# A change to a kernel

A Trainium2 kernel in raw Bass. Each change is traced through the code before it is run; then its result is given, and at the end why.

## The inputs

From the reference program:

~~~python
kernel_name = 'mk_cond_seq_d2_seqx_r8_a44a9b'
~~~

The reference program's inputs, by name, type and shape:

~~~text
x: float32 [16, 128, 128]
cond_1024: float32 [16, 128]
mask_BxS_bk1: bool [16, 128]
L0_cond_norm1_w: float32 [128]
L0_cond_film1_w: float32 [128, 256]
L0_cond_film1_b: float32 [256]
L0_cond_q_w: float32 [128, 128]
L0_cond_q_b: float32 [128]
L0_cond_k_w: float32 [128, 128]
L0_cond_k_b: float32 [128]
L0_cond_v_w: float32 [128, 128]
L0_cond_v_b: float32 [128]
L0_cond_proj_w: float32 [128, 128]
L0_cond_proj_b: float32 [128]
L0_cond_norm2_w: float32 [128]
L0_cond_film2_w: float32 [128, 256]
L0_cond_film2_b: float32 [256]
L0_cond_mlp_w1: float32 [128, 512]
L0_cond_mlp_b1: float32 [512]
L0_cond_mlp_w2: float32 [512, 128]
L0_cond_mlp_b2: float32 [128]
L1_cond_qkv_w: float32 [384, 128]
L1_cond_qkv_b: float32 [384]
L1_cond_proj_w: float32 [128, 128]
L1_cond_proj_b: float32 [128]
L1_cond_fc1_w: float32 [512, 128]
L1_cond_fc1_b: float32 [512]
L1_cond_fc2_w: float32 [128, 512]
L1_cond_fc2_b: float32 [128]
L1_cond_ada_w: float32 [768, 128]
L1_cond_ada_b: float32 [768]
~~~

## The kernel

This version passes the check below. Parts that the changes do not touch are left out, as marked.

~~~python
from contextlib import ExitStack
import concourse.bass as bass
from concourse import mybir
F32 = mybir.dt.float32
F32R = mybir.dt.float32r
BF16 = mybir.dt.bfloat16
I32 = mybir.dt.int32
ALU = mybir.AluOpType
ACT = mybir.ActivationFunctionType
AX = mybir.AxisListType
B, N, C = 16, 128, 128
H, HD = 16, 8
F = 4 * C
FC = F // C
G = 4
EPS = 1e-6
MASKED = -1e9
MASK_ROW, MAX_ROW = 1, 2
TILE, STEP = 32, 4
LEAD = 7
S_BANK = (0, 1, 0, 4)
T_BANK = (2, 5, 2, 3)
UP_BANK = (5, 2, 3, 0, 1) + (4, 2, 3, 0, 1) * 3
DOWN_BANK = (5, 7)
_W = [("cond", B), ("film1", 2 * C), ("film2", 2 * C), ("cols0", 16), ("qt", C), ("kt", C), ("vt", C),
      ("proj", C), ("x_end", 0), ("mlp1", F), ("mlp2", F), ("m_end", 0), ("ada", 6 * C),
      ("cols1", 16), ("q1", C), ("k1", C), ("v1", C), ("proj1", C), ("fc1", F), ("fc2", F)]
W_AT, _n = {}, 0
for _name, _size in _W:
    W_AT[_name] = _n
    _n += _size
W_ALL = _n
_R = [("proj_b", C), ("mlp_b2", C), ("proj1_b", C), ("fc2_b", C), ("gate_b", 2 * C)]
# ... lines 34 to 37 left out
R_ALL = _n
def build(nc, x, weights, rows, mask, gates, out):
    with ExitStack() as ctx:
        def sb(name, shape, dt=F32):
            return ctx.enter_context(nc.sbuf_tensor(name, shape, dt))
        def sem(name):
            return ctx.enter_context(nc.semaphore(name))
        W = sb("W", [128, W_ALL])
        R = sb("R", [128, R_ALL])
        xs = sb("xs", [N, B, C])
        xb = sb("xb", [N, B, C])
        agg = sb("agg", [N, G, 2])
        mean = sb("mean", [N, 2, B])
        rstd = sb("rstd", [N, 4, B])
        var_eps = sb("var_eps", [N, 4, B])
        mean_sq = sb("mean_sq", [N, G])
        bn = sb("bn", [N, G, 6])
        bn_c = sb("bn_c", [N, 2, 6])
        square_sum = sb("square_sum", [N, G])
        stat = sb("stat", [N, B, 2])
        half = sb("half", [N, B])
        ident = sb("ident", [128, 128])
        xn = [sb(f"xn{u}", [N, G, C]) for u in range(2)]
        hT = [sb(f"hT{u}", [C, G, N]) for u in range(2)]
        scale = sb("scale", [C, 4, B])
        shift = sb("shift", [C, 4, B])
        shared = sb("shared", [128, 8, G, N])
        qT, p0 = ([shared[:, n + u] for u in range(2)] for n in (0, 6))
        flat = shared.rearrange("p a g n -> p (a g n)")
        v0 = [flat[:, 1024 + 520 * u:1024 + 520 * u + 516].rearrange("p (g c) -> p g c", g=G) for u in range(2)]
        folded = flat[:, 2064:2064 + 2 * C + 3]
        wvp, key_row, key_mat, query_key, query_bias = (folded[:, a:b] for a, b in (
# ... lines 70 to 76 left out
        bias_a = sb("bias_a", [N, C])
        bcol = sb("bcol", [C, N])
# ... lines 79 to 88 left out
        gtmp = sb("gtmp", [N, G, C])
# ... lines 90 to 93 left out
        aug_rows = nc.dram_tensor("aug_rows", (3, B, N), F32, kind="Internal").ap()
# ... lines 95 to 110 left out
        ps = ctx.enter_context(nc.psum_tensor("ps", [128, 8, 512], F32))
        def bank(i):
            return ps[:, i, :].rearrange("p (g n) -> p g n", g=G)
        def w(name, size=C, at=0):
            a = W_AT[name] + at
            return W[:, a:a + size]
        def row(name, size=C, at=0):
            a = R_AT[name] + at
            return R[:, a:a + size]
        def col(name, j):
            return w(name, 1, j)
        COL = {"q_b": 0, "k_b": 1, "v_b": 2, "n1": 3, "n2": 4, "film1": 5, "film2": 7, "mlp_b1": 9}
        COL1 = {"ada": 0, "v_b": 6, "fc1": 7, "q_b": 11, "k_b": 12}
        names = """x_in0 x_in1 x_in2 x_in3 w_film w_attn0 w_ada w_mlp0 w_block1 rows_in mask_in mask_rin gate_out gate_in y_out
            ident_ok half_ok spare_ok stats_ok fold_mm fold_ok qcol_ok a_xa a_true a_sq a_ms a_xd a_hd film_mm film_one film_ok silu_e silu_one silu_ok
            ada_mm ada_ok gate_ok  wvp_mm wvp_ok bias_ok bcol_ok pbias_ok zero_ok pad_zero aug_ok aug_out aug_in maskb_ok c_vinit
            a_pow a_xn a_xb a_T a_h a_Q a_K a_V a_qT a_kT a_v a_S a_max a_exp a_PT a_pT a_PV a_rden a_res
            b_pow b_xn b_xb b_T b_h b_M1 b_gelu b_M2 b_res
            c_pow c_xb c_gp c_xc c_Tx c_h c_Q c_K c_V c_q c_k c_v c_qs c_ks c_vh
            c_S c_max c_NT c_nm c_nms0 c_nms1 c_T c_exp c_PV c_oT c_T2 c_rden c_on c_T3 c_onT c_pr c_at c_ga c_res c_st
            d_var d_pow d_xn d_xb d_T d_h d_M1 d_gelu d_M2 d_gm d_gp d_res d_w2""".split()
        s = {n: sem(n) for n in names}
        PER_GROUP = 2 * G + 2
        def stats_end(k, g):
            n = G * k + g
            return PER_GROUP * (n if n else 1)
        K_BANK = (7, 6, 6, 6)
        V_BANK = (4, 6, 6, 6)
        block = ctx.enter_context(nc.Block())
        @block.sync
        def _(sp):
            for g in range(2):
                sp.dma_start(xs[:, G * g:G * g + G], x[:, G * g:G * g + G]).then_inc(s[f"x_in{g}"], 16)
            for n, (a, b) in enumerate((("qt", "x_end"), ("ada", "q1"), ("mlp1", "m_end"), ("q1", None))):
                a, b = W_AT[a], W_AT[b] if b else W_ALL
                sp.dma_start(W[:, a:b], weights[:, a:b]).then_inc(s[("w_attn0", "w_ada", "w_mlp0", "w_block1")[n]], 16)
                if n == 0:
                    for g in range(2, 4):
                        sp.dma_start(xs[:, G * g:G * g + G], x[:, G * g:G * g + G]).then_inc(s[f"x_in{g}"], 16)
            sp.dma_start(mask_i, mask.rearrange("b n -> (b n)").partition_broadcast(128)).then_inc(s["mask_in"], 16)
            zeros = gate[:, B // 2:B].rearrange("n b g c -> n (b g c)")
            sp.wait_ge(s["zero_ok"], 1)
            for to in (q_pad, k_pad):
                sp.dma_start(to[:].rearrange("p t b n -> p t (b n)"), zeros.unsqueeze(1).broadcast_to((128, 4, B * N)))\
                    .then_inc(s["pad_zero"], 16)
            for to in vx:
                sp.dma_start(to[:].rearrange("n b z -> n (b z)"), zeros).then_inc(s["pad_zero"], 16)
            sp.wait_ge(s["pad_zero"], 64)
            sp.wait_ge(s["aug_ok"], 3)
            sp.dma_start(aug_rows.rearrange("k b n -> b k n"), aug[:]).then_inc(s["aug_out"], 16)
            sp.wait_ge(s["aug_out"], 16)
            for k, (to, at) in enumerate(((q_pad, MASK_ROW), (k_pad, MASK_ROW), (k_pad, MAX_ROW))):
                sp.dma_start(to[at:128:TILE].rearrange("r t b n -> r t (b n)"),
                             aug_rows[k].rearrange("b n -> (b n)").partition_broadcast(4).unsqueeze(1)
                             .broadcast_to((4, 4, B * N))).then_inc(s["aug_in"], 16)
            sp.wait_ge(s["gate_ok"], 1)
            sp.dma_start(gates, gate_rows[:].rearrange("b g c -> b (g c)")).then_inc(s["gate_out"], 16)
            sp.wait_ge(s["gate_out"], 16)
            sp.wait_ge(s["maskb_ok"], 1)
            sp.dma_start(gate[:], gates.rearrange("b f -> (b f)").partition_broadcast(128)).then_inc(s["gate_in"], 16)
            def spread(to, of, g, signal):
                sp.dma_start(to[0:128:STEP, :, G * g:G * g + G], of[:]).then_inc(s[signal], 16)
            def spread_q(g):
                sp.wait_ge(s["c_q"], g + 1)
                spread(q_pad, q_sb, g, "c_qs")
            def spread_k(g):
                sp.wait_ge(s["c_k"], g + 1)
                spread(k_pad, k_sb, g, "c_ks")
            def shift(b):
                sp.wait_ge(s["c_nm"], b + 1)
                sp.dma_start(q_pad[MAX_ROW:128:TILE, :, b], nmT[b % 2][:]).then_inc(s["c_nms" + "01"[b % 2]], 16)
            spread_q(0)
            spread_k(0)
            for b in range(B):
                if b and b % G == 0 and b // G + 1 < B // G:
                    spread_q(b // G + 1)
                if b % G == 1 and b // G + 1 < B // G:
                    spread_k(b // G + 1)
                shift(b)
                if b == 0:
                    spread_q(1)
            for n, (b, size) in enumerate(((0, G), (G, G), (2 * G, G), (3 * G, 2), (B - 2, 1), (B - 1, 1))):
                sp.wait_ge(s["d_res"], n + 1)
                sp.dma_start(out[:, b:b + size], xs[:, b:b + size]).then_inc(s["y_out"], 16)
            sp.wait_ge(s["y_out"], 6 * 16)
        @block.tensor
        def _(pe):
            mm = nc.tensor.matmul
            def transposes(dst, src, signal):
                for j in range(G):
                    ins = nc.tensor.transpose(dst[:, j], src[:, j], ident[:])
                ins.then_inc(signal, 1)
            def warm(n):
                for _ in range(n):
                    mm(ps[:, 3, 0:N], ident[:], ident[:], start=True, stop=True, skip_group_check=True)
            def a_first_norm():
                for j in range(G):
                    if j == 0:
                        pe.wait_ge(s["a_xn"], 1)
                    elif j == 2:
                        pe.wait_ge(s["a_xd"], 1)
                    ins = nc.tensor.transpose(bank(0 if j < 2 else 4)[:, j], xn[0][:, j], ident[:])
                ins.then_inc(s["a_T"], 1)
            def a_norm(g):
                pe.wait_ge(s["a_xn"], g + 1)
                transposes(bank(0), xn[g % 2], s["a_T"])
            def a_query(g):
                pe.wait_ge(s["a_h"], g + 1)
                pe.wait_ge(s["a_hd"], 1)
                pe.wait_ge(s["fold_ok"], 1)
                if g:
                    pe.wait_ge(s["a_qT"], g)
                mm(ps[:, 1, :], key_mat, hT[g % 2][:], start=True, stop=True).then_inc(s["a_Q"], 1)
            def a_value(g):
                pe.wait_ge(s["wvp_ok"], 1)
                if g:
                    pe.wait_ge(s["a_v"], g)
                for j in range(G):
                    to = ps[:, 3, 129 * j:129 * j + 129] if j < 3 else ps[:, 2, 0:129]
                    ins = mm(to, hT[g % 2][:, j], wvp, start=True, stop=True, skip_group_check=True)
                ins.then_inc(s["a_V"], 1)
            def a_scores(g):
                u = g % 2
                pe.wait_ge(s["a_qT"], g + 1)
                for j in range(G):
                    ins = mm(bank(4 + 3 * u)[:, j], qT[u][:, j], hT[u][:, j], start=True, stop=True, skip_group_check=True)
                ins.then_inc(s["a_S"], 1)
                pe.wait_ge(s["a_v"], g + 1)
            def a_turn(g):
                pe.wait_ge(s["a_exp"], G * (g + 1))
                transposes(bank(5), p0[g % 2], s["a_PT"])
            def a_weighted(g):
                pe.wait_ge(s["a_pT"], g + 1)
                if g:
                    pe.wait_ge(s["a_res"], G * g)
                for j in range(G):
                    ins = mm(bank(6)[:, j], pT0[g % 2][:, j], v0[g % 2][:, j, 0:C], start=True, stop=True, skip_group_check=True)
                ins.then_inc(s["a_PV"], 1)
            def m_norm(p, g, t_bank):
                pe.wait_ge(s[p + "xn"], g + 1)
                if g:
                    pe.wait_ge(s[p + "h"], g)
                transposes(bank(t_bank), xn[g % 2], s[p + "T"])
            def b_up(g, fs=range(FC)):
                for f in fs:
                    if f == 0:
                        pe.wait_ge(s["b_h"], g + 1)
                    if g:
                        pe.wait_ge(s["b_gelu"], FC * (g - 1) + f + 1)
                    mm(ps[:, f, :], w("mlp1", C, C * f), hT[g % 2][:], start=True, stop=True).then_inc(s["b_M1"], 1)
            def b_down(g, js=range(G)):
                pe.wait_ge(s["b_gelu"], FC * (g + 1))
# ... lines 263 to 289 left out
            def d_last(j, o_bank):
                pe.wait_ge(s["d_w2"], j - 1)
                for f in range(FC):
                    ins = mm(bank(o_bank)[:, j], hid[1][:, f, j], hc[j % 2][:, f], start=(f == 0), stop=(f == FC - 1),
                             skip_group_check=True)
                ins.then_inc(s["d_M2"], 1)
            def turn_x(b):
                pe.wait_ge(s["c_xc"], b + 1)
                if b < LEAD + 1:
                    dst = ps[:, 6, N * (b % G):N * (b % G) + N]
                else:
                    dst = ps[:, 7, 2 * N:3 * N]
                nc.tensor.transpose(dst, xc[b % 4][:], ident[:]).then_inc(s["c_Tx"], 1)
            def project_q(g):
                pe.wait_ge(s["c_h"], G * (g + 1))
                mm(ps[:, 6, :], w("q1"), hc[g % 2][:], start=True, stop=True).then_inc(s["c_Q"], 1)
            def project_k(g):
                mm(ps[:, K_BANK[g], :], w("k1"), hc[g % 2][:], start=True, stop=True).then_inc(s["c_K"], 1)
            def project_v(g):
                for j in range(G):
                    ins = mm(bank(V_BANK[g])[:, j], hc[g % 2][:, j], w("v1"), start=True, stop=True,
                             skip_group_check=True)
                ins.then_inc(s["c_V"], 1)
            def second_value(half):
                if half:
                    pe.wait_ge(s["c_vh"], 1)
                for j in (2 * half, 2 * half + 1):
                    mm(ps[:, 7, N * (j % 2):N * (j % 2) + N], hc[1][:, j], w("v1"), start=True, stop=True,
                       skip_group_check=True)
            def heads(held, moved, b, r, t, to):
                some = slice(TILE * r, TILE * r + TILE)
                return mm(bank(to)[:, t], held[some, t, b], moved[some, t, b], start=True, stop=True, skip_group_check=True)
            def score(b, r, t, to):
                return heads(q_pad, k_pad, b, r, t, to)
            def score_t(b, r, t, to):
                return heads(k_pad, q_pad, b, r, t, to)
            def whole_scores(b):
                for t in range(4):
                    for r in range(4):
                        ins = score(b, r, t, r)
                        if t == 3 and r % 2:
                            ins.then_inc(s["c_S"], 1)
            def whole_scores_t(b):
                for t in range(4):
                    for r in range(4):
                        ins = score_t(b, r, t, r)
                        if t == 3 and r > 1:
                            ins.then_inc(s["c_T"], 1)
# ... lines 338 to 346 left out
            def shifted(b):
                pe.wait_ge(s["c_nms" + "01"[b % 2]], 16 * (b // 2 + 1))
# ... lines 349 to 357 left out
            def second_slot(b):
                if b == 2:
                    pe.wait_ge(s["c_v"], 1)
                    pe.wait_ge(s["b_res"], 4)
                pe.wait_ge(s["c_max"], 4 * b + 1)
                pe.wait_ge(s["c_exp"], 4 * (b - 2) + 1)
                slot(b, 1)
            def turn_maxima(b):
                pe.wait_ge(s["c_max"], 4 * b + 4)
                nc.tensor.transpose(ps[0:16, 6 if b else 7, 3 * N:4 * N], nm[b % 2][:], ident[:]).then_inc(s["c_NT"], 1)
# ... lines 368 to 376 left out
            def back_a(b):
                pe.wait_ge(s["c_oT"], 2 * b + 2)
                if b:
                    pe.wait_ge(s["c_on"], b)
                for e in range(2):
                    ins = nc.tensor.transpose(ps[:, 6, 128 * e:128 * e + 128], oT[b % 2][:, e], ident[:])
                ins.then_inc(s["c_T2"], 1)
            def back_b(b):
                pe.wait_ge(s["c_on"], b + 1)
                if b > 1:
                    pe.wait_ge(s["c_at"], b - 1)
                nc.tensor.transpose(ps[:, 7, N:2 * N], on[b % 2][:].rearrange("n h d -> n (h d)"), ident[:]).then_inc(s["c_T3"], 1)
            def back_c(b):
                pe.wait_ge(s["c_onT"], b + 1)
                mm(ps[:, 7, 0:C], onT[b % 2][:], w("proj1"), start=True, stop=True).then_inc(s["c_pr"], 1)
            def between(b):
                g = b - 1
# ... lines 394 to 420 left out
            def project(b):
                g = b // G + 1
                if g < B // G and b % G < 3 and b != 2:
# ... lines 424 to 427 left out
                    (project_q, project_k, project_v)[b % G](g)
            pe.wait_ge(s["ident_ok"], 2)
            warm(10)
            pe.wait_ge(s["w_film"], 16)
            for j in range(4):
                ins = mm(ps[:, 7, B * j:B * j + B], w(("film1", "film2")[j // 2], C, C * (j % 2)), w("cond", B),
                         start=(j == 0), stop=True, skip_group_check=True)
            ins.then_inc(s["film_mm"], 1)
            warm(6)
            pe.wait_ge(s["w_attn0"], 16)
            pe.wait_ge(s["qcol_ok"], 1)
            at = 2 * N
            for lhs, rhs, size in ((w("qt"), col("cols0", COL["k_b"]), 1), (w("qt"), w("kt"), C),
                                   (w("kt"), col("cols0", COL["q_b"]), 1), (qcol[:], col("cols0", COL["k_b"]), 1)):
                ins = mm(ps[:, 6, at:at + size], lhs, rhs, start=True, stop=True, skip_group_check=True)
                at += size
            ins.then_inc(s["fold_mm"], 1)
            a_first_norm()
            mm(ps[:, 5, 0:C], w("vt"), w("proj"), start=True, stop=True, skip_group_check=True).then_inc(s["wvp_mm"], 1)
            pe.wait_ge(s["bcol_ok"], 1)
            mm(ps[:, 7, 0:C], bcol[:], w("proj"), start=True, stop=True, skip_group_check=True).then_inc(s["wvp_mm"], 1)
            a_query(0)
            pe.wait_ge(s["a_xa"], 1)
            a_norm(1)
            a_value(0)
            a_scores(0)
            for g in range(3):
                a_query(g + 1)
                a_value(g + 1)
                if g < 2:
                    a_norm(g + 2)
                if g == 0:
                    pe.wait_ge(s["bias_ok"], 1)
                a_turn(g)
                if g == 2:
                    m_norm("b_", 0, 4)
                a_scores(g + 1)
                a_weighted(g)
            pe.wait_ge(s["w_mlp0"], 16)
            b_up(0)
            a_turn(3)
            m_norm("b_", 1, 4)
            a_weighted(3)
            pe.wait_ge(s["w_ada"], 16)
            pe.wait_ge(s["silu_ok"], 1)
            for n, j in enumerate((1, 4, 0, 3)):
                ins = mm(ps[:, 7, B * n:B * n + B], w("ada", C, C * j), silu[:], start=(n == 0), stop=True,
                         skip_group_check=True)
            for n, j in enumerate((2, 5)):
                mm(ps[0:B, 7, C * n + C:C * n + 2 * C], silu[:], w("ada", C, C * j), start=False, stop=True,
                   skip_group_check=True)
            pe.wait_ge(s["w_block1"], 16)
            pe.wait_ge(s["bcol_ok"], 2)
            mm(ps[:, 7, 3 * C:4 * C], bcol1[:], w("proj1"), start=False, stop=True, skip_group_check=True)\
# ... lines 482 to 572 left out
            d_down(1, 7)
            for f in range(FC):
                d_up(3, f)
            d_down(2, 5)
            d_down(3, 7, range(2))
            pe.wait_ge(s["d_h"], 4)
            d_last(2, 6)
            d_last(3, 2)
        @block.scalar
        def _(act):
            a = nc.scalar.activation
            act.dma_start(W[:, 0:W_AT["qt"]], weights[:, 0:W_AT["qt"]]).then_inc(s["w_film"], 16)
            act.dma_start(R[:, :], rows.partition_broadcast(128)).then_inc(s["rows_in"], 16)
            act.dma_start(mask_ri[:], mask).then_inc(s["mask_rin"], 16)
            act.wait_ge(s["w_film"], 16)
            a(cond_e[:], w("cond", B), ACT.Exp, scale=-1.0).then_inc(s["silu_e"], 1)
            def affine(p, g, k, src, js=range(G)):
                act.wait_ge(s[p + "T"], g + 1)
                for j in js:
                    b = G * g + j
                    ins = a(hT[g % 2][:, j], src[:, j], ACT.Identity, bias=shift[:, k, b:b + 1],
                            scale=scale[:, k, b:b + 1])
                ins.then_inc(s[p + "h"], 1)
            def a_q(g):
                act.wait_ge(s["a_Q"], g + 1)
                a(qT[g % 2], bank(1), ACT.Identity, bias=query_key).then_inc(s["a_qT"], 1)
            def a_v(g):
                act.wait_ge(s["a_V"], g + 1)
                a(v0[g % 2][:, 0:3], ps[:, 3, 0:387].rearrange("n (b c) -> n b c", b=3), ACT.Copy)
                a(v0[g % 2][:, 3], ps[:, 2, 0:129], ACT.Copy).then_inc(s["a_v"], 1)
            def a_exp(g):
                u = g % 2
                act.wait_ge(s["a_true"], 2 * g + 2)
                for j in range(G):
                    a(p0[u][:, j], bank(4 + 3 * u)[:, j], ACT.Exp, bias=emax[:, u, j:j + 1],
                      accum_out=aden[:, u, j:j + 1]).then_inc(s["a_exp"], 1)
            act.wait_ge(s["x_in1"], 16)
            for j in range(G):
                a(gtmp[:, j], xs[:, G + j], ACT.Square, accum_out=square_sum[:, j:j + 1]).then_inc(s["a_sq"], 1)
            act.wait_ge(s["fold_mm"], 1)
            a(folded[:, C:2 * C + 3], ps[:, 6, 2 * N:3 * N + 3], ACT.Copy, scale=C ** -0.5).then_inc(s["fold_ok"], 1)
            act.wait_ge(s["film_ok"], 2)
            affine("a_", 0, 0, bank(0), range(2))
            act.wait_ge(s["wvp_mm"], 1)
            a(wvp[:, 0:C], ps[:, 5, 0:C], ACT.Copy).then_inc(s["wvp_ok"], 1)
            act.wait_ge(s["a_pow"], 2)
            for j in range(2, G):
                ins = a(xn[1][:, j], xs[:, G + j], ACT.Copy, scale=rstd[:, 0, G + j:G + j + 1])
            ins.then_inc(s["a_xa"], 1)
            a_q(0)
            affine("a_", 1, 0, bank(0))
            a_v(0)
            a_exp(0)
            for g in range(1, 4):
                a_q(g)
# ... lines 628 to 633 left out
            def b_gelus(g, fs=range(FC)):
                for f in fs:
                    act.wait_ge(s["b_M1"], FC * g + f + 1)
                    if g > 1:
                        act.wait_ge(s["b_M2"], g - 1)
                    a(hid[g % 2][:, f], bank(f), ACT.Gelu, bias=col("cols0", COL["mlp_b1"] + f)).then_inc(s["b_gelu"], 1)
# ... lines 640 to 646 left out
            def front_h(b):
                act.wait_ge(s["c_Tx"], {0: G, G: LEAD + 1}.get(b, b + 1))
                act.wait_ge(s["ada_ok"], 1)
                src = ps[:, 6, N * (b % G):N * (b % G) + N] if b < LEAD + 1 else ps[:, 7, 2 * N:3 * N]
                a(hc[b // G % 2][:, b % G], src, ACT.Identity, bias=shift[:, 2, b:b + 1],
                  scale=scale[:, 2, b:b + 1]).then_inc(s["c_h"], 1)
            def front_k(g):
                act.wait_ge(s["c_K"], g + 1)
                if g:
                    act.wait_ge(s["c_ks"], 16 * g)
                a(k_sb[:], bank(K_BANK[g]), ACT.Identity, bias=col("cols1", COL1["k_b"])).then_inc(s["c_k"], 1)
            def second_v(half):
                v = ps[:, 7, 0:2 * N].rearrange("n (a k d) -> n a k d", k=2, d=HD)
                slots = vx[1][:].rearrange("n b (a z) -> n (b a) z", z=64)[:, 16 * half:16 * half + 16]
                for k in range(2):
                    ins = a(slots[:, :, 48 * k:48 * k + HD], v[:, :, k], ACT.Copy)
                ins.then_inc(s["c_v" if half else "c_vh"], 1)
            def front_v(g):
                act.wait_ge(s["c_V"], g + 1 if g < 2 else g)
                v = ps[:, V_BANK[g], :].rearrange("n (a k d) -> n a k d", k=2, d=HD)
                slots = vx[g % 2][:].rearrange("n b (a z) -> n (b a) z", z=64)
                for k in range(2):
                    ins = a(slots[:, :, 48 * k:48 * k + HD], v[:, :, k], ACT.Copy)
                ins.then_inc(s["c_v"], 1)
            def weights_of(b, r, of):
                act.wait_ge(s["c_T"], 2 * b + (1 if b < B - 2 and r > 1 or r == 2 else 2))
                a(pT[b % 2][:, r], bank(of), ACT.Exp, scale=HD ** -0.5).then_inc(s["c_exp"], 1)
            def turned_o(b):
                act.wait_ge(s["c_T3"], b + 1)
                if b:
                    act.wait_ge(s["c_pr"], b)
                else:
                    act.wait_ge(s["c_Tx"], LEAD + 6)
                a(onT[b % 2][:], ps[:, 7, N:2 * N], ACT.Copy).then_inc(s["c_onT"], 1)
            def back_o(b):
                act.wait_ge(s["c_PV"], b + 1)
                for e in range(2):
                    a(oT[b % 2][:, e], ps[:, 7, N * e:N * e + N], ACT.Copy).then_inc(s["c_oT"], 1)
            def projected(b):
                act.wait_ge(s["c_pr"], b + 1)
                if b > 1:
                    act.wait_ge(s["c_ga"], b - 1)
                a(attn[b % 2][:], ps[:, 7, 0:C], ACT.Copy).then_inc(s["c_at"], 1)
# ... lines 690 to 710 left out
            def d_gelu(g, f):
                n = FC * g + f
                act.wait_ge(s["d_M1"], n + 1)
                if g > 1:
                    act.wait_ge(s["d_M2"], (g - 1) * 2)
                a(hid[g % 2][:, f], bank(UP_BANK[n]), ACT.Gelu_apprx_tanh, bias=col("cols1", COL1["fc1"] + f))\
                    .then_inc(s["d_gelu"], 1)
# ... lines 718 to 723 left out
            for b in range(G, 2 * G):
                front_h(b)
            act.wait_ge(s["spare_ok"], 1)
            a(spare[:], spare[:], ACT.Exp)
            for b in range(1, B):
# ... lines 729 to 731 left out
            def last_exps(b):
                for r in (2, 3, 0, 1):
                    weights_of(b, r, r)
# ... lines 735 to 756 left out
        def _(dve):
            v = nc.vector
            v.memset(half[:], -0.5).then_inc(s["half_ok"], 1)
            v.memset(spare[:], 0.0).then_inc(s["spare_ok"], 1)
            def statistics(k, g):
                ok = s["stats_ok"]
                base = stats_end(k, g) - PER_GROUP
                if base:
                    dve.wait_ge(ok, base)
                for j in range(G):
                    v.bn_stats(bn[:, j], xs[:, G * g + j]).then_inc(ok, 1)
                for j in range(G):
                    dve.wait_ge(ok, base + j + 1)
                    v.bn_aggr(agg[:, j], bn[:, j]).then_inc(ok, 1)
                ve = var_eps[:, k, G * g:G * g + G]
                dve.wait_ge(ok, base + 2 * G)
                if k < 2:
                    v.tensor_tensor(mean_sq[:], agg[:, :, 0], agg[:, :, 0], ALU.mult).then_inc(ok, 1)
                    dve.wait_ge(ok, base + 2 * G + 1)
                    v.scalar_tensor_tensor(out=ve, in0=agg[:, :, 1], scalar=EPS, in1=mean_sq[:], op0=ALU.add, op1=ALU.add)\
                        .then_inc(ok, 1)
                else:
                    v.tensor_copy(mean[:, 0, G * g:G * g + G], agg[:, :, 0]).then_inc(ok, 1)
                    v.tensor_scalar(ve, agg[:, :, 1], EPS, None, ALU.add).then_inc(ok, 1)
            def d_norm(g):
                dve.wait_ge(s["d_pow"], g + 1)
                if g > 1:
                    dve.wait_ge(s["d_T"], g - 1)
                for j in range(G):
                    b = G * g + j
                    ins = v.tensor_scalar(xn[g % 2][:, j], xs[:, b], stat[:, b, 0:1], rstd[:, 3, b:b + 1],
                                          ALU.subtract, ALU.mult)
                ins.then_inc(s["d_xn"], 1)
            dve.wait_ge(s["x_in0"], 16)
            statistics(0, 0)
            dve.wait_ge(s["film_mm"], 1)
            for k, c in enumerate(("film1", "film2")):
                v.tensor_scalar(scale[:, k, :], ps[:, 7, 2 * B * k:2 * B * k + B], col("cols0", COL[c]), 1.0,
                                ALU.add, ALU.add).then_inc(s["film_one"], 1)
                v.tensor_scalar(shift[:, k, :], ps[:, 7, 2 * B * k + B:2 * B * k + 2 * B],
                                col("cols0", COL[c] + 1), None, ALU.add).then_inc(s["film_one"], 1)
            dve.wait_ge(s["film_one"], 4)
            for k, n in enumerate(("n1", "n2")):
                v.tensor_scalar(scale[:, k, :], scale[:, k, :], col("cols0", COL[n]), None, ALU.mult)\
                    .then_inc(s["film_ok"], 1)
            dve.wait_ge(s["a_pow"], 1)
            for j in range(2, G):
                ins = v.tensor_scalar(xn[0][:, j], xs[:, j], rstd[:, 0, j:j + 1], None, ALU.mult)
            ins.then_inc(s["a_xd"], 1)
            dve.wait_ge(s["silu_e"], 1)
            v.tensor_scalar(cond_s[:], cond_e[:], 1.0, None, ALU.add).then_inc(s["silu_one"], 1)
            dve.wait_ge(s["silu_one"], 1)
            v.reciprocal(cond_r[:], cond_s[:]).then_inc(s["silu_one"], 1)
            dve.wait_ge(s["silu_one"], 2)
            v.tensor_tensor(silu[:], w("cond", B), cond_r[:], ALU.mult).then_inc(s["silu_ok"], 1)
            dve.wait_ge(s["a_T"], 1)
            dve.wait_ge(s["film_ok"], 2)
            for j in range(2, G):
                ins = v.tensor_scalar(hT[0][:, j], bank(4)[:, j], scale[:, 0, j:j + 1], shift[:, 0, j:j + 1],
                                      ALU.mult, ALU.add)
            ins.then_inc(s["a_hd"], 1)
            dve.wait_ge(s["wvp_mm"], 2)
            dve.wait_ge(s["rows_in"], 16)
            v.tensor_tensor(bias_a[:], ps[:, 7, 0:C], row("proj_b"), ALU.add).then_inc(s["bias_ok"], 1)
            dve.wait_ge(s["x_in2"], 16)
            statistics(0, 2)
            def a_max(g):
                u = g % 2
                dve.wait_ge(s["a_S"], g + 1)
                v.tensor_reduce(amax[:, u, :], bank(4 + 3 * u), AX.X, ALU.max, negate=True).then_inc(s["a_max"], 1)
                dve.wait_ge(s["a_max"], g + 1)
                dve.wait_ge(s["a_v"], g + 1)
                row_term = v0[u][:, :, C]
                v.scalar_tensor_tensor(out=amax[:, u, :], in0=amax[:, u, :], scalar=query_bias, in1=row_term,
                                       op0=ALU.subtract, op1=ALU.subtract).then_inc(s["a_true"], 1)
                dve.wait_ge(s["a_true"], 2 * g + 1)
                v.scalar_tensor_tensor(out=emax[:, u, :], in0=amax[:, u, :], scalar=query_bias, in1=row_term,
                                       op0=ALU.add, op1=ALU.add).then_inc(s["a_true"], 1)
            def a_turn(g):
                dve.wait_ge(s["a_PT"], g + 1)
                v.tensor_copy(pT0[g % 2][:], bank(5)).then_inc(s["a_pT"], 1)
            def a_residual(g):
# ... lines 839 to 844 left out
                for j in range(G):
                    b = G * g + j
                    v.scalar_tensor_tensor(out=xs[:, b], in0=bank(6)[:, j], scalar=arden[:, u, j:j + 1], in1=xb[:, b],
                                           op0=ALU.mult, op1=ALU.add).then_inc(s["a_res"], 1)
            dve.wait_ge(s["x_in3"], 16)
            statistics(0, 3)
# ... lines 851 to 862 left out
            def b_residual(g):
                b = G * g
                dve.wait_ge(s["b_M2"], g + 1)
                dve.wait_ge(s["b_xb"], g + 1)
                v.tensor_tensor(xs[:, b:b + G], bank(5), xb[:, b:b + G], ALU.add).then_inc(s["b_res"], 1)
                dve.wait_ge(s["b_res"], g + 1)
            def d_residual(g, j, n):
# ... lines 870 to 872 left out
                o = bank(DOWN_BANK[g % 2])[:, rows]
                v.tensor_tensor(gmul[g % 2][:, rows], o, gate[:, b:b + n, 1, :], ALU.mult).then_inc(s["d_gm"], 1)
                dve.wait_ge(s["d_gm"], g + 1 + j // 2)
                dve.wait_ge(s["d_xb"], g + 1)
                v.tensor_tensor(xs[:, b:b + n], gmul[g % 2][:, rows], xb[:, b:b + n], ALU.add).then_inc(s["d_res"], 1)
            dve.wait_ge(s["ada_mm"], 1)
            for n, j in enumerate((1, 4, 0, 3)):
# ... lines 880 to 883 left out
            v.tensor_tensor(gate_rows[:].rearrange("b g c -> b (g c)"), ps[0:B, 7, C:3 * C], row("gate_b", 2 * C)[0:B, :],
                            ALU.add).then_inc(s["gate_ok"], 1)
            v.tensor_tensor(pbias1[:], ps[:, 7, 3 * C:4 * C], row("proj1_b"), ALU.add).then_inc(s["pbias_ok"], 1)
            b_residual(0)
            statistics(2, 0)
            def front_q(g):
                dve.wait_ge(s["c_Q"], g + 1)
                dve.wait_ge(s["maskb_ok"], 1)
                if g:
                    dve.wait_ge(s["c_qs"], 16 * g)
                v.scalar_tensor_tensor(out=q_sb[:], in0=bank(6), scalar=col("cols1", COL1["q_b"]),
                                       in1=mask_b[:, G * g:G * g + G], op0=ALU.add, op1=ALU.mult).then_inc(s["c_q"], 1)
            def maximum(b, r, of):
                dve.wait_ge(s["c_S"], 2 * b + 1 + r // 2)
                v.tensor_reduce(nm[b % 2][:, 4 * r:4 * r + 4], bank(of), AX.X, ALU.max, negate=True).then_inc(s["c_max"], 1)
            def turned_max(b):
                dve.wait_ge(s["c_NT"], b + 1)
                v.tensor_copy(nmT[b % 2][:], ps[0:16, 6 if b else 7, 3 * N:4 * N]).then_inc(s["c_nm"], 1)
            def normalise(b):
                o = ps[:, 6, 0:256].rearrange("n (h z) -> n h z", z=16)
                dve.wait_ge(s["c_T2"], b + 1)
                v.reciprocal(rden[b % 2][:], o[:, :, HD]).then_inc(s["c_rden"], 1)
                dve.wait_ge(s["c_rden"], b + 1)
                v.tensor_tensor(on[b % 2][:], o[:, :, 0:HD], rden[b % 2][:].unsqueeze(2).broadcast_to((N, 16, HD)), ALU.mult)\
                    .then_inc(s["c_on"], 1)
            def next_statistics(b):
                dve.wait_ge(s["c_res"], b + 1)
                v.bn_stats(bn_c[:, b % 2], xs[:, b]).then_inc(s["c_st"], 1)
                dve.wait_ge(s["c_st"], 2 * b + 1)
                v.bn_aggr(stat[:, b], bn_c[:, b % 2]).then_inc(s["c_st"], 1)
            def step(b):
                maximum(b, 0, S_BANK[0])
# ... lines 916 to 925 left out
            def sums(b):
                dve.wait_ge(s["c_PV"], b + 1)
                v.tensor_copy(oT[b % 2][:].rearrange("c e n -> c (e n)"), ps[:, 4, 0:2 * N]).then_inc(s["c_oT"], 2)
# ... lines 929 to 973 left out
            for j in (2, 3):
                b = 3 * G + j
                dve.wait_ge(s["d_M2"], 6 + j)
                dve.wait_ge(s["d_xb"], 4)
                v.tensor_tensor(xs[:, b], bank(6 if j == 2 else 2)[:, j], xb[:, b], ALU.add).then_inc(s["d_res"], 1)
        @block.gpsimd
        def _(pool):
            p = nc.gpsimd
            p.memset(ident[:], 0.0).then_inc(s["ident_ok"], 1)
            pool.wait_ge(s["ident_ok"], 1)
            p.affine_select(out=ident[:], in_=ident[:], compare_op=ALU.not_equal, fill=1.0, base=0,
                            pattern=[[-1, 128]], channel_multiplier=1).then_inc(s["ident_ok"], 1)
            p.memset(aug[:, 2, :], 1.0).then_inc(s["aug_ok"], 1)
            p.memset(gate[:, B // 2:B].rearrange("n b g c -> n (b g c)"), 0.0).then_inc(s["zero_ok"], 1)
            def root(k, g, signal):
                if k == 0 and g == 1:
                    pool.wait_ge(s["a_sq"], G)
                    p.tensor_scalar(var_eps[:, 0, G:2 * G], square_sum[:], 1.0 / C, EPS, ALU.mult, ALU.add).then_inc(s["a_ms"], 1)
                    pool.wait_ge(s["a_ms"], 1)
                elif k < 3:
                    pool.wait_ge(s["stats_ok"], stats_end(k, g))
                else:
                    pool.wait_ge(s["c_st"], 2 * G * (g + 1))
                    p.tensor_scalar(var_eps[:, k, G * g:G * g + G], stat[:, G * g:G * g + G, 1], 1.0, EPS, ALU.mult, ALU.add)\
                        .then_inc(s["d_var"], 1)
                    pool.wait_ge(s["d_var"], g + 1)
                pool.wait_ge(s["half_ok"], 1)
                p.tensor_tensor(rstd[:, k, G * g:G * g + G], var_eps[:, k, G * g:G * g + G], half[:, 0:G], ALU.pow)\
                    .then_inc(signal, 1)
            def bias_add(g, bias, signal):
                b = G * g
                p.tensor_tensor(xb[:, b:b + G], xs[:, b:b + G], bias.unsqueeze(1).broadcast_to((N, G, C)), ALU.add)\
                    .then_inc(signal, 1)
            def norm(k, g, p_, js=range(G)):
                root(k, g, s[p_ + "pow"])
                pool.wait_ge(s[p_ + "pow"], g + 1)
                if g > 1:
                    pool.wait_ge(s[p_ + "T"], g - 1)
                elif k == 1:
                    pool.wait_ge(s["a_T"], g + 3)
                for j in js:
                    b = G * g + j
                    ins = p.tensor_scalar(xn[g % 2][:, j], xs[:, b], rstd[:, k, b:b + 1], 0.0, ALU.mult, ALU.add)
                ins.then_inc(s[p_ + "xn"], 1)
            pool.wait_ge(s["ident_ok"], 2)
            pool.wait_ge(s["w_film"], 16)
            p.tensor_scalar(qcol[:], ident[:], 0.0, col("cols0", COL["q_b"]), ALU.mult, ALU.add).then_inc(s["qcol_ok"], 1)
            p.tensor_scalar(bcol[:], ident[:], 0.0, col("cols0", COL["v_b"]), ALU.mult, ALU.add).then_inc(s["bcol_ok"], 1)
            norm(0, 0, "a_", range(2))
            norm(0, 1, "a_", range(2))
            pool.wait_ge(s["bias_ok"], 1)
            bias_add(0, bias_a[:], s["a_xb"])
            norm(0, 2, "a_")
            bias_add(1, bias_a[:], s["a_xb"])
            norm(0, 3, "a_")
            bias_add(2, bias_a[:], s["a_xb"])
            bias_add(3, bias_a[:], s["a_xb"])
            def next_bias(g):
                pool.wait_ge(s["a_res"], G * (g + 1))
                bias_add(g, row("mlp_b2"), s["b_xb"])
            pool.wait_ge(s["rows_in"], 16)
            norm(1, 0, "b_")
            next_bias(0)
            pool.wait_ge(s["w_ada"], 16)
            p.tensor_scalar(bcol1[:], ident[:], 0.0, col("cols1", COL1["v_b"]), ALU.mult, ALU.add).then_inc(s["bcol_ok"], 1)
            pool.wait_ge(s["mask_rin"], 16)
            p.tensor_scalar(aug[:, 0, :], mask_ri[:], 1.0, 0.0, ALU.mult, ALU.add).then_inc(s["aug_ok"], 1)
            p.tensor_scalar(aug[:, 1, :], mask_ri[:], -MASKED, MASKED, ALU.mult, ALU.add).then_inc(s["aug_ok"], 1)
            norm(1, 1, "b_")
            next_bias(1)
            pool.wait_ge(s["mask_in"], 16)
            p.tensor_scalar(mask_b[:].rearrange("p b n -> p (b n)"), mask_i, 1.0, 0.0,
                            ALU.mult, ALU.add).then_inc(s["maskb_ok"], 1)
            norm(1, 2, "b_")
            next_bias(2)
# ... lines 1049 to 1056 left out
            def front_x(b):
                pool.wait_ge(s["c_pow"], b // G + 1)
                if b > 3:
                    pool.wait_ge(s["c_Tx"], b - 3)
                p.tensor_scalar(xc[b % 4][:], xs[:, b], mean[:, 0, b:b + 1], rstd[:, 2, b:b + 1], ALU.subtract, ALU.mult)\
                    .then_inc(s["c_xc"], 1)
            def prepare(b):
                p.tensor_tensor(gtmp[:, b % 2], gate[:, b, 0, :], pbias1[:], ALU.mult).then_inc(s["c_gp"], 1)
                pool.wait_ge(s["c_gp"], b + 1)
                p.tensor_tensor(xb[:, b], xs[:, b], gtmp[:, b % 2], ALU.add).then_inc(s["c_xb"], 1)
            def residual(b):
                pool.wait_ge(s["c_at"], b + 1)
                p.tensor_tensor(gated[b % 2][:], attn[b % 2][:], gate[:, b, 0, :], ALU.mult).then_inc(s["c_ga"], 1)
                pool.wait_ge(s["c_ga"], b + 1)
                pool.wait_ge(s["c_xb"], b + 1)
                p.tensor_tensor(xs[:, b], gated[b % 2][:], xb[:, b], ALU.add).then_inc(s["c_res"], 1)
            for b in range(LEAD + 1):
                if b % G == 0:
# ... lines 1075 to 1078 left out
            def d_bias(g):
                b = G * g
                pool.wait_ge(s["c_res"], b + G)
                p.tensor_tensor(gtmp[:], gate[:, b:b + G, 1, :], row("fc2_b").unsqueeze(1).broadcast_to((N, G, C)),
                                ALU.mult).then_inc(s["d_gp"], 1)
                pool.wait_ge(s["d_gp"], g + 1)
                p.tensor_tensor(xb[:, b:b + G], xs[:, b:b + G], gtmp[:], ALU.add).then_inc(s["d_xb"], 1)
                pool.wait_ge(s["d_xb"], g + 1)
            def first_norm(g):
                pool.wait_ge(s["d_pow"], g + 1)
                for j in range(G):
                    b = G * g + j
                    ins = p.tensor_scalar(xn[g][:, j], xs[:, b], stat[:, b, 0:1], rstd[:, 3, b:b + 1], ALU.subtract, ALU.mult)
                ins.then_inc(s["d_xn"], 1)
# ... lines 1093 to 1125 left out
def kernel(**inputs):
# ... lines 1127 to 1132 left out
    def columns(*vectors):
        cols = np.concatenate([v.reshape(-1, 128) for v in vectors]).T
        return np.concatenate([cols, np.zeros((128, 16 - cols.shape[1]), np.float32)], axis=1)
# ... lines 1136 to 1158 left out
    aps = [nc.dram_tensor(n, v.shape, mybir.dt.from_np(v.dtype), kind="ExternalInput").ap() for n, v in in_map.items()]
    gates = nc.dram_tensor("gates", (B, 2 * C), F32, kind="Internal").ap()
    out = nc.dram_tensor("out", (N, B, C), F32, kind="ExternalOutput").ap()
# ... lines 1162 to 1165 left out
~~~

## The check

Each version is built for the chip and then run in the instruction-level simulator with its race detector on. The run must end, and the outputs must be finite and agree with the reference within bounds. A version can fail by a data race, a semaphore race, a deadlock, NaN or inf, wrong values, a read of memory that it has not written, or a refusal by the build. The simulator fills memory that was never written with NaN and refuses most reads of bytes that still belong to an earlier tile. The race detector takes semaphore waits and drains, with what follows from them, as order. Queue order serves between TensorE's matmuls and transposes, except in the row-tile case below; on another engine it does not order a compute instruction's write after an earlier compute instruction's read, whatever the distance. It also counts as data races, when nothing orders them, two engines on one PSUM bank and 32-partition quadrant, reads included; two matmuls from different row tiles of one tiling mode into one bank and quadrant; and two Pool instructions in which different Q7 cores both read or both write the same 16 partitions, the cores being counted from each operand's start partition. A wait on an engine's compute instruction covers its earlier compute instructions. Most reads of SBUF or PSUM bytes last written under another tensor's name are refused, padding included.

## Change 1, to the kernel above

~~~diff
--- before.py
+++ after.py
@@ -54,6 +54,7 @@
         bn = sb("bn", [N, G, 6])
         bn_c = sb("bn_c", [N, 2, 6])
         square_sum = sb("square_sum", [N, G])
+        first_sum = sb("first_sum", [N, 2])
         stat = sb("stat", [N, B, 2])
         half = sb("half", [N, B])
         ident = sb("ident", [128, 128])
@@ -122,7 +123,7 @@
         COL = {"q_b": 0, "k_b": 1, "v_b": 2, "n1": 3, "n2": 4, "film1": 5, "film2": 7, "mlp_b1": 9}
         COL1 = {"ada": 0, "v_b": 6, "fc1": 7, "q_b": 11, "k_b": 12}
         names = """x_in0 x_in1 x_in2 x_in3 w_film w_attn0 w_ada w_mlp0 w_block1 rows_in mask_in mask_rin gate_out gate_in y_out
-            ident_ok half_ok spare_ok stats_ok fold_mm fold_ok qcol_ok a_xa a_true a_sq a_ms a_xd a_hd film_mm film_one film_ok silu_e silu_one silu_ok
+            ident_ok half_ok spare_ok stats_ok fold_mm fold_ok qcol_ok a_xa a_true a_first a_TA a_sq0 a_ms0 a_sq a_ms a_xd a_hd film_mm film_one film_ok silu_e silu_one silu_ok
             ada_mm ada_ok gate_ok  wvp_mm wvp_ok bias_ok bcol_ok pbias_ok zero_ok pad_zero aug_ok aug_out aug_in maskb_ok c_vinit
             a_pow a_xn a_xb a_T a_h a_Q a_K a_V a_qT a_kT a_v a_S a_max a_exp a_PT a_pT a_PV a_rden a_res
             b_pow b_xn b_xb b_T b_h b_M1 b_gelu b_M2 b_res
@@ -133,7 +134,7 @@
         PER_GROUP = 2 * G + 2
         def stats_end(k, g):
             n = G * k + g
-            return PER_GROUP * (n if n else 1)
+            return PER_GROUP * (n - 1)
         K_BANK = (7, 6, 6, 6)
         V_BANK = (4, 6, 6, 6)
         block = ctx.enter_context(nc.Block())
@@ -141,12 +142,12 @@
         def _(sp):
             for g in range(2):
                 sp.dma_start(xs[:, G * g:G * g + G], x[:, G * g:G * g + G]).then_inc(s[f"x_in{g}"], 16)
-            for n, (a, b) in enumerate((("qt", "x_end"), ("ada", "q1"), ("mlp1", "m_end"), ("q1", None))):
+            sp.dma_start(R[:, :], rows.partition_broadcast(128)).then_inc(s["rows_in"], 16)
+            for g in range(2, 4):
+                sp.dma_start(xs[:, G * g:G * g + G], x[:, G * g:G * g + G]).then_inc(s[f"x_in{g}"], 16)
+            for n, (a, b) in enumerate((("ada", "q1"), ("mlp1", "m_end"), ("q1", None))):
                 a, b = W_AT[a], W_AT[b] if b else W_ALL
-                sp.dma_start(W[:, a:b], weights[:, a:b]).then_inc(s[("w_attn0", "w_ada", "w_mlp0", "w_block1")[n]], 16)
-                if n == 0:
-                    for g in range(2, 4):
-                        sp.dma_start(xs[:, G * g:G * g + G], x[:, G * g:G * g + G]).then_inc(s[f"x_in{g}"], 16)
+                sp.dma_start(W[:, a:b], weights[:, a:b]).then_inc(s[("w_ada", "w_mlp0", "w_block1")[n]], 16)
             sp.dma_start(mask_i, mask.rearrange("b n -> (b n)").partition_broadcast(128)).then_inc(s["mask_in"], 16)
             zeros = gate[:, B // 2:B].rearrange("n b g c -> n (b g c)")
             sp.wait_ge(s["zero_ok"], 1)
@@ -205,21 +206,23 @@
                     mm(ps[:, 3, 0:N], ident[:], ident[:], start=True, stop=True, skip_group_check=True)
             def a_first_norm():
                 for j in range(G):
-                    if j == 0:
-                        pe.wait_ge(s["a_xn"], 1)
-                    elif j == 2:
-                        pe.wait_ge(s["a_xd"], 1)
+                    pe.wait_ge(s[("a_xn", "a_xd")[j % 2]], j // 2 + 1)
                     ins = nc.tensor.transpose(bank(0 if j < 2 else 4)[:, j], xn[0][:, j], ident[:])
-                ins.then_inc(s["a_T"], 1)
+                    if j % 2:
+                        ins.then_inc(s[("a_TA", "a_T")[j // 2]], 1)
+            def a_first_query():
+                pe.wait_ge(s["fold_ok"], 1)
+                for half in range(2):
+                    pe.wait_ge(s[("a_hd", "a_h")[half]], 1)
+                    ins = mm(ps[:, 1, 2 * N * half:2 * N * half + 2 * N], key_mat, hT[0][:, 2 * half:2 * half + 2],
+                             start=True, stop=True, skip_group_check=True)
+                ins.then_inc(s["a_Q"], 1)
             def a_norm(g):
-                pe.wait_ge(s["a_xn"], g + 1)
+                pe.wait_ge(s["a_xn"], g + 2)
                 transposes(bank(0), xn[g % 2], s["a_T"])
             def a_query(g):
                 pe.wait_ge(s["a_h"], g + 1)
-                pe.wait_ge(s["a_hd"], 1)
-                pe.wait_ge(s["fold_ok"], 1)
-                if g:
-                    pe.wait_ge(s["a_qT"], g)
+                pe.wait_ge(s["a_qT"], g)
                 mm(ps[:, 1, :], key_mat, hT[g % 2][:], start=True, stop=True).then_inc(s["a_Q"], 1)
             def a_value(g):
                 pe.wait_ge(s["wvp_ok"], 1)
@@ -446,7 +449,7 @@
             mm(ps[:, 5, 0:C], w("vt"), w("proj"), start=True, stop=True, skip_group_check=True).then_inc(s["wvp_mm"], 1)
             pe.wait_ge(s["bcol_ok"], 1)
             mm(ps[:, 7, 0:C], bcol[:], w("proj"), start=True, stop=True, skip_group_check=True).then_inc(s["wvp_mm"], 1)
-            a_query(0)
+            a_first_query()
             pe.wait_ge(s["a_xa"], 1)
             a_norm(1)
             a_value(0)
@@ -582,8 +585,11 @@
         def _(act):
             a = nc.scalar.activation
             act.dma_start(W[:, 0:W_AT["qt"]], weights[:, 0:W_AT["qt"]]).then_inc(s["w_film"], 16)
-            act.dma_start(R[:, :], rows.partition_broadcast(128)).then_inc(s["rows_in"], 16)
+            act.dma_start(W[:, W_AT["qt"]:W_AT["x_end"]], weights[:, W_AT["qt"]:W_AT["x_end"]]).then_inc(s["w_attn0"], 16)
             act.dma_start(mask_ri[:], mask).then_inc(s["mask_rin"], 16)
+            act.wait_ge(s["x_in0"], 16)
+            for j in range(2, G):
+                a(gtmp[:, j], xs[:, j], ACT.Square, accum_out=first_sum[:, j - 2:j - 1]).then_inc(s["a_sq0"], 1)
             act.wait_ge(s["w_film"], 16)
             a(cond_e[:], w("cond", B), ACT.Exp, scale=-1.0).then_inc(s["silu_e"], 1)
             def affine(p, g, k, src, js=range(G)):
@@ -607,12 +613,13 @@
                     a(p0[u][:, j], bank(4 + 3 * u)[:, j], ACT.Exp, bias=emax[:, u, j:j + 1],
                       accum_out=aden[:, u, j:j + 1]).then_inc(s["a_exp"], 1)
             act.wait_ge(s["x_in1"], 16)
+            act.wait_ge(s["a_sq0"], 2)
             for j in range(G):
                 a(gtmp[:, j], xs[:, G + j], ACT.Square, accum_out=square_sum[:, j:j + 1]).then_inc(s["a_sq"], 1)
             act.wait_ge(s["fold_mm"], 1)
             a(folded[:, C:2 * C + 3], ps[:, 6, 2 * N:3 * N + 3], ACT.Copy, scale=C ** -0.5).then_inc(s["fold_ok"], 1)
-            act.wait_ge(s["film_ok"], 2)
-            affine("a_", 0, 0, bank(0), range(2))
+            act.wait_ge(s["film_ok"], 1)
+            affine("a_", 0, 0, bank(4), range(2, G))
             act.wait_ge(s["wvp_mm"], 1)
             a(wvp[:, 0:C], ps[:, 5, 0:C], ACT.Copy).then_inc(s["wvp_ok"], 1)
             act.wait_ge(s["a_pow"], 2)
@@ -787,34 +794,44 @@
                     ins = v.tensor_scalar(xn[g % 2][:, j], xs[:, b], stat[:, b, 0:1], rstd[:, 3, b:b + 1],
                                           ALU.subtract, ALU.mult)
                 ins.then_inc(s["d_xn"], 1)
-            dve.wait_ge(s["x_in0"], 16)
-            statistics(0, 0)
-            dve.wait_ge(s["film_mm"], 1)
-            for k, c in enumerate(("film1", "film2")):
+            def film(k):
+                dve.wait_ge(s["film_mm"], 1)
+                c, n = (("film1", "n1"), ("film2", "n2"))[k]
                 v.tensor_scalar(scale[:, k, :], ps[:, 7, 2 * B * k:2 * B * k + B], col("cols0", COL[c]), 1.0,
                                 ALU.add, ALU.add).then_inc(s["film_one"], 1)
                 v.tensor_scalar(shift[:, k, :], ps[:, 7, 2 * B * k + B:2 * B * k + 2 * B],
                                 col("cols0", COL[c] + 1), None, ALU.add).then_inc(s["film_one"], 1)
-            dve.wait_ge(s["film_one"], 4)
-            for k, n in enumerate(("n1", "n2")):
+                dve.wait_ge(s["film_one"], 2 * k + 2)
                 v.tensor_scalar(scale[:, k, :], scale[:, k, :], col("cols0", COL[n]), None, ALU.mult)\
                     .then_inc(s["film_ok"], 1)
+            dve.wait_ge(s["x_in0"], 16)
+            for j in range(2):
+                v.bn_stats(bn[:, j], xs[:, j]).then_inc(s["a_first"], 1)
+            for j in range(2):
+                dve.wait_ge(s["a_first"], j + 1)
+                v.bn_aggr(agg[:, j], bn[:, j]).then_inc(s["a_first"], 1)
+            dve.wait_ge(s["a_first"], 4)
+            v.tensor_tensor(mean_sq[:, 0:2], agg[:, 0:2, 0], agg[:, 0:2, 0], ALU.mult).then_inc(s["a_first"], 1)
+            dve.wait_ge(s["a_first"], 5)
+            v.scalar_tensor_tensor(out=var_eps[:, 0, 0:2], in0=agg[:, 0:2, 1], scalar=EPS, in1=mean_sq[:, 0:2],
+                                   op0=ALU.add, op1=ALU.add).then_inc(s["a_first"], 1)
+            film(0)
             dve.wait_ge(s["a_pow"], 1)
-            for j in range(2, G):
-                ins = v.tensor_scalar(xn[0][:, j], xs[:, j], rstd[:, 0, j:j + 1], None, ALU.mult)
-            ins.then_inc(s["a_xd"], 1)
+            for j in (1, 3):
+                v.tensor_scalar(xn[0][:, j], xs[:, j], rstd[:, 0, j:j + 1], None, ALU.mult).then_inc(s["a_xd"], 1)
+            dve.wait_ge(s["a_TA"], 1)
+            dve.wait_ge(s["film_ok"], 1)
+            for j in range(2):
+                ins = v.tensor_scalar(hT[0][:, j], bank(0)[:, j], scale[:, 0, j:j + 1], shift[:, 0, j:j + 1],
+                                      ALU.mult, ALU.add)
+            ins.then_inc(s["a_hd"], 1)
+            film(1)
             dve.wait_ge(s["silu_e"], 1)
             v.tensor_scalar(cond_s[:], cond_e[:], 1.0, None, ALU.add).then_inc(s["silu_one"], 1)
             dve.wait_ge(s["silu_one"], 1)
             v.reciprocal(cond_r[:], cond_s[:]).then_inc(s["silu_one"], 1)
             dve.wait_ge(s["silu_one"], 2)
             v.tensor_tensor(silu[:], w("cond", B), cond_r[:], ALU.mult).then_inc(s["silu_ok"], 1)
-            dve.wait_ge(s["a_T"], 1)
-            dve.wait_ge(s["film_ok"], 2)
-            for j in range(2, G):
-                ins = v.tensor_scalar(hT[0][:, j], bank(4)[:, j], scale[:, 0, j:j + 1], shift[:, 0, j:j + 1],
-                                      ALU.mult, ALU.add)
-            ins.then_inc(s["a_hd"], 1)
             dve.wait_ge(s["wvp_mm"], 2)
             dve.wait_ge(s["rows_in"], 16)
             v.tensor_tensor(bias_a[:], ps[:, 7, 0:C], row("proj_b"), ALU.add).then_inc(s["bias_ok"], 1)
@@ -986,7 +1003,12 @@
             p.memset(aug[:, 2, :], 1.0).then_inc(s["aug_ok"], 1)
             p.memset(gate[:, B // 2:B].rearrange("n b g c -> n (b g c)"), 0.0).then_inc(s["zero_ok"], 1)
             def root(k, g, signal):
-                if k == 0 and g == 1:
+                if k == 0 and g == 0:
+                    pool.wait_ge(s["a_sq0"], 2)
+                    p.tensor_scalar(var_eps[:, 0, 2:G], first_sum[:], 1.0 / C, EPS, ALU.mult, ALU.add).then_inc(s["a_ms0"], 1)
+                    pool.wait_ge(s["a_ms0"], 1)
+                    pool.wait_ge(s["a_first"], 6)
+                elif k == 0 and g == 1:
                     pool.wait_ge(s["a_sq"], G)
                     p.tensor_scalar(var_eps[:, 0, G:2 * G], square_sum[:], 1.0 / C, EPS, ALU.mult, ALU.add).then_inc(s["a_ms"], 1)
                     pool.wait_ge(s["a_ms"], 1)
@@ -1019,7 +1041,10 @@
             pool.wait_ge(s["w_film"], 16)
             p.tensor_scalar(qcol[:], ident[:], 0.0, col("cols0", COL["q_b"]), ALU.mult, ALU.add).then_inc(s["qcol_ok"], 1)
             p.tensor_scalar(bcol[:], ident[:], 0.0, col("cols0", COL["v_b"]), ALU.mult, ALU.add).then_inc(s["bcol_ok"], 1)
-            norm(0, 0, "a_", range(2))
+            root(0, 0, s["a_pow"])
+            pool.wait_ge(s["a_pow"], 1)
+            for j in (0, 2):
+                p.tensor_scalar(xn[0][:, j], xs[:, j], rstd[:, 0, j:j + 1], 0.0, ALU.mult, ALU.add).then_inc(s["a_xn"], 1)
             norm(0, 1, "a_", range(2))
             pool.wait_ge(s["bias_ok"], 1)
             bias_add(0, bias_a[:], s["a_xb"])
~~~

### Trace

1. The diff, hunk by hunk.
- New SBUF `first_sum` [N,2]. New semaphores `a_first`, `a_TA`, `a_sq0`, `a_ms0`.
- `stats_end` becomes `PER_GROUP * (n - 1)`.
- Sync loads R after x groups 0 and 1, then x groups 2 and 3, then ada, mlp1 and q1. `w_attn0` moves to the scalar queue.
- PE: `a_first_norm` alternates waits on `a_xn` and `a_xd` and increments `a_TA` and `a_T`. `a_first_query` makes two matmuls into bank 1. `a_norm` waits `g + 2`. `a_query` loses two waits.
- ACT: squares of xs 2 and 3 into `gtmp` and `first_sum`. The first affine reads bank 4, items 2 and 3, after `film_ok` 1.
- DVE: `film(k)` is split. Statistics for items 0 and 1 use `a_first`. `xn[0]` items 1 and 3 are made here, then `hT[0]` items 0 and 1 from bank 0, then `film(1)`.
- Pool: `root(0, 0)` joins two sources. `xn[0]` items 0 and 2 are made here, with one `a_xn` each.

2. Statistics counts. `statistics(0, 0)` is gone, so the first `stats_ok` user is `statistics(0, 2)`: n=2, end 10, base 0. `statistics(0, 3)` ends at 20 with base 10. Group (1,0) has n=4, end 30, base 20, and (2,0) has n=8, end 70. Pool's `norm(0, 2)` waits 10. The counts agree with one fewer set of ten.

3. Does `statistics(0, 2)` overwrite `bn`, `agg` or `mean_sq` while the first block still reads them? With base 0 there is no wait at its head. DVE has earlier passed `a_pow` 1, which Pool gives only after `a_first` 6, the last reader. That closes all three buffers.

4. Loads. `w_attn0` still receives 16 from a single DMA covering qt to x_end. The name tuple on sync has three entries for three ranges: `w_ada`, `w_mlp0`, `w_block1`. Row readers on DVE and Pool still wait `rows_in` 16, now given by sync. The cols0 columns lie before "qt", inside the `w_film` load.

5. ACT squares. The wait on `x_in0` precedes them. They write `gtmp[:, 2]`, `gtmp[:, 3]` and `first_sum` columns 0 and 1. The later squares rewrite all of `gtmp` after `a_sq0` 2, so the write after write is ordered. Pool reads `first_sum` after `a_sq0` 2, and writes `var_eps[:, 0, 2:4]`. DVE writes 0:2 and signals `a_first` 6: two `bn_stats`, two `bn_aggr`, the product and the sum. Pool waits 6 and its own `a_ms0`, so `pow` reads four written values. All operands are SBUF, which Pool may access.

6. Normalised inputs. Pool item 0 makes `a_xn` 1, item 2 makes 2, `norm(0, 1)` makes 3. `a_norm(1)` waits 3, `a_norm(2)` waits 4, `a_norm(3)` waits 5. Transposes wait in turn for `a_xn` 1, `a_xd` 1, `a_xn` 2, `a_xd` 2. Pool's reads of xs group 0 follow `x_in0` through `a_sq0`. `norm(0, 2)` overwrites `xn[0]` after `a_T` 1, which follows all four transposes.

7. Banks 0 and 4. Items 0 and 1 go to bank 0 and end with `a_TA`; DVE reads them after `a_TA` 1 while PE writes bank 4. ACT reads bank 4 after `a_T` 1. `a_norm(1)` rewrites bank 0 only after `a_first_query` has waited `a_hd` 1, the DVE reader. These accesses are ordered.

8. First query. The halves cover bank 1 columns 0:256 and 256:512, both N=256, within one bank. They wait for `a_hd` 1 and `a_h` 1 in turn, then give one `a_Q`. `a_query(1)` waits `a_qT` 1, as the removed conditional did for g=1. The `fold_ok` wait has passed before it. No gap appears.

9. Scale and shift. The affine for k=0 waits `film_ok` 1, given by `film(0)` after `film_one` 2. `film(1)` waits `film_one` 4. Later ACT uses of k=1 follow `a_true` increments, which DVE issues after `film(1)`.

10. Who still reads bank 7 when PE writes it again? The film matmuls fill `ps[:, 7, 0:64]`: items 0:16 and 16:32 for k=0, 32:48 and 48:64 for k=1. In the earlier code all four DVE reads preceded `a_xd`, on which PE waited before `a_first_norm` finished. Now only `film(0)` precedes `a_xd`. `film(1)` comes after `a_hd` on DVE, and reads `ps[:, 7, 32:48]` and `ps[:, 7, 48:64]`.

11. The next PE write there is `mm(ps[:, 7, 0:C], bcol[:], w("proj"), ...)`, columns 0:128. Before it PE has waited `a_xd` 2, then `bcol_ok` 1, which Pool gives before its first root. Neither follows `film(1)`. The wait on `a_hd` sits in `a_first_query`, after this matmul, and even `a_hd` precedes `film(1)` on DVE.

12. Could DVE's side give the opposite order? `film(1)` waits `film_mm` 1 and has passed `a_TA` 1 and `film_ok` 1. `a_TA` comes from transpose 1, before the bcol matmul. The wait on `wvp_mm` 2 comes only later. Neither direction is ordered. The columns 32:64 overlap on all partitions, and the Trainium skill's PSUM page says a TensorE write and a VectorE read of one bank and quadrant collide even at different addresses.

13. Remaining waits for deadlock. `film(0)` needs `film_mm`, issued before PE needs DVE. Pool needs `a_sq0`, which ACT gives before it waits on PE. `silu_e` comes early on ACT. No cycle shows. The reuse waits in the omitted ACT lines cannot be checked here, and the finding does not rest on them.

14. Ranking. The only fault found is the unordered pair in bank 7: the two PSUM reads of `film(1)` against the bcol matmul. It is missing on every schedule and can also corrupt scale and shift for k=1, but the race detector should report it before values are compared.

Verdict before the run: it fails with a data race (chance of passing: 3 in 100).

### Result

The version failed with a data race.

~~~text
PsumBankConflict: PSUM bank conflict (core 0): DVE READ(ps) and the earlier PE WRITE(ps) both use PSUM bank 7, partitions 0-31, and nothing orders them: the earlier instruction is PE instruction #30 and engine DVE is only synchronized with PE instructions through #26.
Prior Instruction I-179 :  PE Matmult wait:S[bcol_ok]>=1 out=[dt.float32@ps_set+3584:[[4096, 128], [1, 128]]] in=[dt.float32@W_set+928:[[4400, 128], [1, 128]], dt.float32@bcol_set:[[128, 128], [1, 128]]] start_tensor_calc=True stop_tensor_calc=True tile_size=(128, 128) tile_position=(0, 0)  update:S[wvp_mm]++1
Current Instruction I-2324 : DVE TensorScalarPtr wait:S[film_mm]>=1 out=[dt.float32@scale_set+16:[[64, 128], [1, 16]]] in=[dt.float32@ps_set+3616:[[4096, 128], [1, 16]], dt.float32@W_set+535:[[4400, 128], [1, 1]], 1] op0=AluOpType.add reverse0=False op1=AluOpType.add reverse1=False apply_transpose=False is_tensor_scalar_addr=False is_scalar_tensor_tensor=False is_tensor_tensor_scan=False negate_second_output=False  update:S[film_one]++1
~~~

## Trying a fix

Steps 10 to 12 found this. PE #30 is the bcol matmul into bank 7 (3584); the DVE read at 3616, column 32, writing `scale_set+16`, is `film(1)`. #26 is transpose 1, known through `a_TA`. PE must await `film_ok` 2, best after `a_first_query`, which needs no `film(1)`.

~~~diff
--- before.py
+++ after.py
@@ -448,7 +448,8 @@
             a_first_norm()
             mm(ps[:, 5, 0:C], w("vt"), w("proj"), start=True, stop=True, skip_group_check=True).then_inc(s["wvp_mm"], 1)
+            a_first_query()
             pe.wait_ge(s["bcol_ok"], 1)
+            pe.wait_ge(s["film_ok"], 2)
             mm(ps[:, 7, 0:C], bcol[:], w("proj"), start=True, stop=True, skip_group_check=True).then_inc(s["wvp_mm"], 1)
-            a_first_query()
             pe.wait_ge(s["a_xa"], 1)
             a_norm(1)
~~~

`film_ok` 2 comes from the last instruction of `film(1)`, so both PSUM reads finish before the matmul overwrites bank 7. DVE reaches it after `a_TA`, without needing `wvp_mm` 2. The first query needs only `fold_ok`, `a_hd` and `a_h`, so no cycle forms, and `wvp_mm` keeps its order of counts. The main remaining risk is a second fault in left-out lines, such as a reader of the k=1 columns or a changed count. Chance of passing: 88 in 100.

The patched version passed the check.

The run confirms that the order closes the reported race and causes no deadlock; the patched version was not run on a chip. The patch cures the fault. It gives up the bcol matmul's place before the first query. The cause says "PE must await `film_ok` 2", but `film_one` 4 already follows both PSUM reads, so a wait on it would do. The move was not tested apart from the wait.

## Why change 1 failed

The rule is the check's: two engines on one PSUM bank and quadrant need an order, reads included. The Trainium skill's PSUM page supports it, with collisions raising an error and spoiling reads. The matmul also overwrites columns 32:64, so a chip could get wrong film values (not run). Before the change, PE's wait on `a_xd` ahead of its third transpose covered all four film reads.

The trace in hindsight. The forecast was right. Steps 10 to 12 decided it, by asking which DVE reads of bank 7 had left the cover of `a_xd`, then testing both directions of order. Step 13 left the omitted ACT waits open; the patched version, which differs only in the bcol matmul's place and one added wait, shows no deadlock there. The wrong values that step 14 thought possible were not shown, since the run stopped at the race.

To carry over. When a block of PSUM reads is split and part moves after a semaphore that another engine uses as cover, list the next writer of that bank and quadrant on another engine and check that it and the moved reads are still ordered, whichever columns it writes. Where it overwrites the columns read, its waits must follow the reads.
